# A change to a kernel

A Trainium2 kernel in raw Bass. Each change is traced through the code before it is run; then its result is given, and at the end why.

## The inputs

The reference program's inputs, by name, type and shape:

~~~text
x: float32 [16, 256, 256]
ctx_1024: float32 [16, 120, 256]
mask_BxSxS2_ik1: int32 [16, 256, 120]
L0_xattn_Wq: float32 [256, 256]
L0_xattn_Wkv: float32 [256, 512]
L0_ffn_W1: float32 [8, 256, 1024]
L0_ffn_b1: float32 [8, 1024]
L0_ffn_W2: float32 [8, 1024, 256]
L0_ffn_b2: float32 [8, 256]
L0_ffn_gate_W: float32 [256, 8]
L0_ffn_shared_W: float32 [256, 256]
L0_ffn_shared_b: float32 [256]
L0_ffn_gamma: float32 [256]
L0_ffn_beta: float32 [256]
L1_xattn_Wq: float32 [256, 256]
L1_xattn_Wk: float32 [256, 256]
L1_xattn_Wv: float32 [256, 256]
L1_ffn_weight: float32 [256, 256]
L1_ffn_bias: float32 [256]
~~~

## The kernel

This version passes the check below. Parts that the changes do not touch are left out, as marked.

~~~python
from collections import namedtuple
from contextlib import ExitStack
import numpy as np
import concourse.bass as bass
from concourse import mybir
from concourse.bass import IndirectOffsetOnAxis
F32 = mybir.dt.float32
BF16 = mybir.dt.bfloat16
I32 = mybir.dt.int32
U32 = mybir.dt.uint32
ALU = mybir.AluOpType
ACT = mybir.ActivationFunctionType
AX = mybir.AxisListType
P = 128
B, S, D = 16, 256, 256
TOK = B * S
TILES = TOK // P
# ... lines 18 to 21 left out
E, HID = 8, 1024
HB = HID // P
SLOT_TILES = 2 * TILES + E - 1
# ... lines 25 to 27 left out
SPARE = P
CHUNK_RING = 5
CHUNKS = 16
CHUNK = TILES // CHUNKS * D
# ... lines 32 to 50 left out
def ge(eng, sem, value):
    if isinstance(value, int) and value <= 0:
        return
    eng.wait_ge(sem, value)
# ... lines 55 to 61 left out
def build(nc, x, ctx, mask, wq0, wkv0, w1, b1, w2, b2, gate_w, shared_w, shared_b, gamma, beta,
# ... lines 63 to 65 left out
    x2_d = scratch("x2_rows", (TOK, D))
    xn2_d = scratch("xn2_rows", (TOK + SPARE, D))
    shared_d = scratch("shared_rows", (TOK, D))
    acc_d = scratch("ffn_rows", (TOK + SPARE, D))
    bucket_d = scratch("buckets", (E * TOK + P, 2))
    outer = ExitStack()
    with outer:
        def sb(name, shape, dt=F32, stack=outer):
            return stack.enter_context(nc.sbuf_tensor(name, shape, dt))
        def late(name, shape, dt=F32):
            return outer.enter_context(nc.sbuf_tensor(name, shape, dt, side="right"))
        def sem(name):
            return outer.enter_context(nc.semaphore(name))
        ident = sb("ident", [P, P])
        past = {}
        s_w1 = sem("w1_loaded")
        s_w2 = sem("w2_loaded")
        s_b12 = sem("expert_biases_loaded")
        weights = ExitStack()
        w1_sb = sb("w1_sb", [P, E * KC * HID], F32, weights)
        w2_sb = sb("w2_sb", [P, E * HB * D], F32, weights)
        rows = ExitStack()
        logits = sb("logits", [P, TILES * E], F32, rows)
        b1_rows = sb("b1_rows", [E * HB, P], F32, rows)
        gathered = sb("b_rows", [P, 4, D], F32, rows)
        early = dict(iw=sb("b_slots", [P, SLOT_TILES, 2], F32, rows),
                     xg=[gathered[:, i, :] for i in range(4)],
                     xT=sb("b_rowsT", [P, D], F32, rows), b1T=sb("b_b1T", [P, E * HB], F32, rows),
                     b1c=[sb(f"b_b1_{i}", [P, HB], F32, rows) for i in range(2)],
                     spare=sb("b_spare", [P, CHUNK_RING * CHUNK], F32, rows))
        routing = routing_phase(nc, sem, rows, logits, gathered, bucket_d, xn2_d, acc_d)
        starts = {}
# ... lines 98 to 104 stand in the diff
            half=late("c_minus_half", [P, 2]),
            s_w=sem("c_attention_weights"), s_fw=sem("c_ffn_weight"), s_vec=sem("c_vectors"))
        experts = expert_phase(nc, sem, past, routing, starts, ident, w1_sb, w2_sb,
                               b1_rows, s_b12, b2, s_w1, s_w2, early,
                               bucket_d, xn2_d, shared_d, acc_d,
                               second, gamma, wq1, wk1, wv1, ffn_w, ffn_b)
        rows.close()
        weights.close()
        last = second_phase(nc, sem, past, ident, second, mask, x2_d, acc_d, ctx, out)
        with nc.Block() as block:
            @block.sync
            def _(sp):
                attention.sync(sp)
                experts.sync(sp)
                last.sync(sp)
            @block.gpsimd
            def _(pool):
                attention.gpsimd(pool)
                experts.gpsimd(pool)
                last.gpsimd(pool)
            @block.tensor
            def _(pe):
                attention.tensor(pe)
                experts.tensor(pe)
                last.tensor(pe)
            @block.vector
            def _(dve):
                attention.vector(dve)
                experts.vector(dve)
                last.vector(dve)
            @block.scalar
            def _(act):
                attention.scalar(act)
                experts.scalar(act)
                last.scalar(act)
def routing_phase(nc, sem, rows, logits, gathered, bucket_d, xn2_d, acc_d):
    def sb(name, shape, dt=F32):
        return rows.enter_context(nc.sbuf_tensor(name, shape, dt))
    GT = TILES // GROUPS
    NL = SLOT_TILES - EARLY_TILES
    WIDE = [P, GT, E]
    RANGES = ((0, FIRST_TILES), (FIRST_TILES, EARLY_TILES), (EARLY_TILES, SLOT_TILES))
    for g, (n0, n1) in enumerate(RANGES[0:2]):
        assert 2 * (g + 1) * GT * P - E * (P - 1) > (n1 - 1) * P
    ones_b = sb("r_ones", [P, P], BF16)
    before_b = sb("r_before", [P, P], BF16)
    down = sb("r_down", [P, E])
    first_row = sb("r_first_row", [P, E])
    base_b = [sb(f"r_base{g}", [P, GT + 1, E], BF16) for g in range(GROUPS)]
    tile_no = sb("r_tile_no", [P, NL])
    row_no = sb("r_row_no", [P, NL])
    to_spare = sb("r_to_spare", [P, NL])
    ints = sb("r_ints", [P, NL], I32)
    fill = gathered[:, 0:2, :].rearrange("p a (q c) -> p (a q) c", c=2)
    fill_end = sb("r_fill_end", [P, 2])
    zero = gathered[:, 2, :]
    pay = sb("r_pay", [P, TILES, 2, 2])
    place = sb("r_place", [P, TILES, 2], I32)
    mx = sb("r_mx", [P, GT])
    pb = sb("r_probs", WIDE)
    sm = sb("r_sum", [P, GT])
    rest = sb("r_rest", WIDE)
    oh = [sb(f"r_choice{k}", WIDE) for k in range(2)]
    sel = sb("r_sel", [P, GT + 1, E], BF16)
    best = sb("r_best", [P, GT])
    tmp = sb("r_tmp", WIDE)
    pk = sb("r_pk", [P, 2, GT])
    rank = sb("r_rank", [P, GT + 1, E])
    posk = sb("r_posk", [P, GT, 2])
    total = sb("r_total", [P, E])
    nt_i = sb("r_ntiles_i", [P, E], I32)
    nt = [sb(f"r_ntiles{i}", [P, E]) for i in range(4)]
    start = sb("r_start", [P, E])
    offset = sb("r_offset", [P, E])
    taken = sb("r_taken", [P, E])
    more = sb("r_more", [P, E])
    ended = sb("r_ended", [P, NL, E])
    begun = sb("r_begun", [P, NL, E])
    te = sb("r_te", [P, NL])
# ... lines 184 to 186 left out
    s_c = sem("r_constants")
# ... lines 188 to 208 left out
    def constants(pool, part):
# ... lines 210 to 214 left out
        if part == 0:
# ... lines 216 to 218 left out
            const(pool.memset(zero, 0.0))
            const(pool.memset(fill, 0.0))
            const(pool.memset(fill_end[:], 0.0))
            const(pool.iota(ints[:, 0:E], [[-1, E]], base=E, channel_multiplier=0))
        elif part == 1:
            made()
            const(pool.affine_select(out=before_b[:], in_=before_b[:], compare_op=ALU.is_gt,
                                     fill=0.0, base=0, pattern=[[1, P]], channel_multiplier=-1))
            const(pool.tensor_copy(down[:], ints[:, 0:E]))
            made()
            const(pool.tensor_scalar(first_row[:], down[:], -float(TOK), float(E * TOK), ALU.mult,
                                     ALU.add))
# ... lines 231 to 235 left out
        elif part == 2:
# ... lines 237 to 240 left out
            const(pool.tensor_scalar(to_spare[:], tile_no[:], -float(P), float(E * TOK), ALU.mult,
                                     ALU.add))
            made()
        else:
            fill_i = fill.bitcast(I32).rearrange("p (a q) c -> p a q c", q=P)
# ... lines 246 to 248 left out
            const(pool.iota(pay[:].bitcast(I32)[:, :, :, 0], [[P, TILES], [0, 2]], base=0,
                            channel_multiplier=1))
            assert made_of[0] == CONSTANTS, made_of[0]
    def fill_buckets(sp, part):
        sp.wait_ge(s_c, CONSTANTS)
        if part == 0:
            sp.dma_start(bucket_d[0:E * TOK, :].rearrange("(p n) c -> p n c", p=P), fill
                         ).then_inc(s_fill, 16)
        elif part == 1:
            sp.dma_start(bucket_d[E * TOK:E * TOK + P, :], fill_end[:]).then_inc(s_fill, 16)
            sp.dma_start(acc_d[TOK:, :], zero).then_inc(s_fill, 16)
        else:
            late_rows = TOK - UNMADE * P
            sp.dma_start(xn2_d[late_rows:, :].rearrange("(n p) d -> p n d", p=P),
                         zero.unsqueeze(1).broadcast_to([P, UNMADE + SPARE // P, D])
# ... lines 264 to 268 left out
    def choose(dve, g, part):
        lg = logits[:, g * GT * E:(g + 1) * GT * E].rearrange("p (t e) -> p t e", e=E)
# ... lines 271 to 276 left out
        elif part == 1:
            dve.wait_ge(s_exp, g + 1)
            done(dve, dve.tensor_reduce(sm[:], pb[:], AX.X, ALU.add))
# ... lines 280 to 287 left out
        elif part in (3, 5):
# ... lines 289 to 291 left out
            if k == 0:
                done(dve, dve.scalar_tensor_tensor(out=rest[:], in0=oh[0][:], scalar=-4.0,
                                                   in1=pb[:], op0=ALU.mult, op1=ALU.add))
            else:
                ge(dve, s_rank, g)
                dve.tensor_tensor(sel[:, 0:GT], oh[0][:], oh[1][:], ALU.add).then_inc(s_sel, 1)
        elif part == 6:
            done(dve, dve.tensor_tensor(sm[:], pk[:, 0, :], pk[:, 1, :], ALU.add))
# ... lines 300 to 303 left out
        else:
            dve.wait_ge(s_sel, g + 1)
            done(dve, dve.tensor_reduce(total[:], sel[:, 0:GT].rearrange("p t e -> p e t"), AX.X,
                                        ALU.add))
            dve.tensor_tensor(base_b[g + 1][:], base_b[g][:], over_t(total[:], GT + 1), ALU.add
# ... lines 309 to 329 left out
    def places(dve, g):
        dve.wait_ge(s_rk, g + 1)
        for k in range(2):
            done(dve, dve.tensor_tensor(tmp[:], rank[:, 0:GT], oh[k][:], ALU.mult))
            done(dve, dve.tensor_reduce(posk[:, :, k], tmp[:], AX.X, ALU.add))
        dve.tensor_copy(place[:, g * GT:(g + 1) * GT, :], posk[:]).then_inc(s_place, 1)
    def put(pool, t, k):
# ... lines 337 to 342 left out
        pool.indirect_dma_start(bucket_d, IndirectOffsetOnAxis(place[:, t, k:k + 1], 0),
                                pay[:, t, k, :], None).then_inc(s_put[g // 2], 16)
    def table(dve, g, part):
# ... lines 346 to 350 left out
        if part == 0:
# ... lines 352 to 354 left out
            else:
                dve.wait_ge(s_rk, GROUPS if last_table else g + 1)
                done(dve, dve.tensor_tensor(start[:], rank[:, GT], first_row[:], ALU.subtract))
                done(dve, dve.scalar_tensor_tensor(out=start[:], in0=taken[:], scalar=-float(P),
                                                   in1=start[:], op0=ALU.mult, op1=ALU.add))
                done(dve, dve.tensor_scalar(nt_i[:], start[:], float(P - 1) if last_table else 0.0, None,
                                            ALU.add))
            done(dve, dve.tensor_scalar(nt_i[:], nt_i[:], 7, None, ALU.logical_shift_right))
            done(dve, dve.tensor_copy(nt[0][:], nt_i[:]))
        elif part == 1:
            w = 1
            for i in range(3):
                a, c = nt[i], nt[i + 1]
                dve.tensor_copy(c[:, 0:w], a[:, 0:w])
                done(dve, dve.tensor_tensor(c[:, w:], a[:, w:], a[:, 0:E - w], ALU.add))
                w *= 2
            done(dve, dve.tensor_tensor(begin[:], last[:], nt[0][:], ALU.subtract))
            done(dve, dve.scalar_tensor_tensor(out=offset[:], in0=begin[:], scalar=-float(P),
                                               in1=first_row[:], op0=ALU.mult, op1=ALU.add))
            if g > 0:
                done(dve, dve.scalar_tensor_tensor(out=offset[:], in0=taken[:], scalar=float(P),
                                                   in1=offset[:], op0=ALU.mult, op1=ALU.add))
        elif part == 2:
# ... lines 378 to 380 left out
            done(dve, dve.tensor_reduce(te[:, 0:n], ended[:, 0:n], AX.X, ALU.add))
            done(dve, dve.tensor_scalar(tile_expert[:, n0:n1], te[:, 0:n], float(E - 1), None,
                                        ALU.min))
        else:
            done(dve, dve.tensor_tensor(begun[:, 0:n], begun[:, 0:n], ended[:, 0:n], ALU.subtract))
            if not last_table:
                done(dve, dve.tensor_reduce((more if g else taken)[:],
                                            begun[:, 0:n].rearrange("p n e -> p e n"),
                                            AX.X, ALU.add))
            if g == 1:
                done(dve, dve.tensor_tensor(taken[:], taken[:], more[:], ALU.add))
            done(dve, dve.tensor_tensor(begun[:, 0:n], begun[:, 0:n], over_t(offset[:], n), ALU.mult))
            done(dve, dve.tensor_reduce(ro[:, 0:n], begun[:, 0:n], AX.X, ALU.add))
            if last_table:
                done(dve, dve.tensor_tensor(te[:, 0:n], ended[:, 0:n, E - 1], to_spare[:, 0:n],
                                            ALU.mult))
                done(dve, dve.tensor_tensor(ro[:, 0:n], ro[:, 0:n], te[:, 0:n], ALU.add))
            dve.tensor_tensor(tile_row[:, n0:n1], ro[:, 0:n], row_no[:, 0:n], ALU.add
                              ).then_inc(s_tab, 1)
    return Routing(constants, fill_buckets, choose, exps, count, keep_count, places, put, table,
# ... lines 401 to 407 stand in the diff
            return st.enter_context(nc.sbuf_tensor(name, shape, dt))
        def ps(name, shape, dt=F32):
            return st.enter_context(nc.psum_tensor(name, shape, dt))
        SG = D + E
        RG = 4
# ... lines 413 to 420 stand in the diff
        qT = sb("a_qT", [P, KC, S])
        kT = sb("a_kT", [P, KC, CTX])
        kbd = sb("a_kbd", [P, KC, 2, CTX])
        pr = [sb(f"a_probs{h}", [P, 8, CTX]) for h in range(2)]
        pT = [sb(f"a_probsT{h}", [P, 4, P]) for h in range(2)]
        vaug = [sb(f"a_vaug{i}", [P, H, VB]) for i in range(2)]
        mx = [sb(f"a_max{h}", [P, 8]) for h in range(2)]
        wsg = sb("a_wsg", [P, KC, SG])
        sb_bc = sb("a_shared_b", [P, D])
        bet = sb("a_beta", [P, D])
        half = sb("a_minus_half", [P, 2])
        band = sb("a_band", [P, 8])
        odd = sb("a_odd", [P, 4])
# ... lines 434 to 440 stand in the diff
        shr = [sb(f"a_shared{u}", [P, D]) for u in range(2)]
        bn1 = sb("a_bn1", [P, 2, 6])
        mv1 = sb("a_mv1", [P, 2, 2])
        ve1 = sb("a_var_eps1", [P, 2])
        rstd1 = sb("a_rstd1", [P, 2])
        nm1 = sb("a_minus_mean1", [P, 2])
        nb1 = sb("a_norm_bias1", [P, 2])
        bn2 = sb("a_bn2", [P, 6])
        mv2 = sb("a_mv2", [P, 2])
        ve2 = sb("a_var_eps2", [P, 1])
        rstd2 = sb("a_rstd2", [P, 1])
        S_ps = ps("a_S", [P, RG, 512])
        T_ps = [ps(f"a_T{h}", [P, 512]) for h in range(2)]
        O_ps = ps("a_O", [P, 512])
        M_ps = ps("a_M", [P, 512])
        ctxT_ps = T_ps[0][:, 0:KC * CTX].rearrange("p (k n) -> p k n", k=KC)
        xnT_ps = T_ps[1][:, :].rearrange("p (k n) -> p k n", k=KC)
        v_ps = T_ps[1][0:CTX, 0:D]
        k_ps = O_ps[:, 0:KC * CTX].rearrange("p (k n) -> p k n", k=KC)
        q_ps = O_ps[:, :].rearrange("p (k n) -> p k n", k=KC)
# ... lines 461 to 469 stand in the diff
        s_xnT_p = sem("a_xnT_psum")
        s_xnT = sem("a_xnT_ready")
        s_ctxT_p = sem("a_ctxT_psum")
        s_ctxT = sem("a_ctxT_ready")
        s_k_p = sem("a_k_psum")
        s_k = sem("a_k_ready")
        s_kbd = sem("a_kbd_ready")
        s_q_p = sem("a_q_psum")
        s_q = sem("a_q_ready")
        s_v_p = sem("a_v_psum")
        s_v = sem("a_v_ready")
        s_S = sem("a_scores")
        s_mx = sem("a_max_ready")
        s_sub = sem("a_scores_less_max")
        s_exp = sem("a_exp_ready")
        s_T_p = sem("a_probsT_psum")
        s_T = sem("a_probsT_ready")
        s_pv = sem("a_pv_psum")
        s_oT = sem("a_oT_ready")
# ... lines 489 to 491 left out
        s_x2 = sem("a_x2_ready")
# ... lines 493 to 501 left out
        s_sg_p = sem("a_shared_gate_psum")
        s_sg = sem("a_shared_gate_read")
        x_b = x.rearrange("b (u p) d -> b p u d", p=P)
        x_t = x.rearrange("b (u p) d -> (b u p) d", p=P)
        def batch(b):
            return 0 <= b < B
        def tile(t):
            return 0 <= t < TILES
        CYCLES = range(-2, B)
        GT = routing.GT
        B1_AT = 3
        FIRST_PUT = 9
        counts = M_ps[:, 512 - routing.RANKS:512]
        b1_at = M_ps[:, 512 - E * HB:512]
        def group_step(b):
            return (b - 5) // 4, (b - 5) % 4
        def counted_in(b):
            g, step = group_step(b)
            return g if step == 3 and 0 <= g < 2 else None
        def sync(sp):
# ... lines 522 to 540 stand in the diff
                sp.wait_ge(s_x2b, t + 1)
                sp.dma_start(x2_d[t * P:(t + 1) * P, :], x2[t % 2][:]
                             ).then_inc(s_x2st[t % 2], 16)
            def store_xn2(t):
                if not tile(t):
                    return
                sp.wait_ge(s_xn2, t + 1)
                if t == 2 * GT:
                    sp.wait_ge(routing.s_fill, 64)
                sp.dma_start(xn2_d[t * P:(t + 1) * P, :], xn2[t % 2][:]
                             ).then_inc(s_xn2st[t % 2], 16)
            def store_shared(t):
                if not tile(t):
                    return
                sp.wait_ge(s_sg, t + 1)
                sp.dma_start(shared_d[t * P:(t + 1) * P, :], shr[t % 2][:]).then_inc(s_shst[t % 2], 16)
            def load_expert_weights(b):
                if not batch(b):
                    return
                sp.dma_start(w1_sb[:, b * HID:(b + 1) * HID],
                             w1.rearrange("e d h -> (e d) h")[b * P:(b + 1) * P, :]
                             ).then_inc(s_w1, 16)
                rows = E * HID // B
                cols = rows // P * D
                sp.dma_start(w2_sb[:, b * cols:(b + 1) * cols]
                             .rearrange("p (c d) -> p c d", d=D),
                             w2.rearrange("e h d -> (e h) d")[b * rows:(b + 1) * rows, :]
                             .rearrange("(c p) d -> p c d", p=P)).then_inc(s_w2, 16)
            def load_weights():
                sp.dma_start(wkv[:], wkv0.rearrange("(k p) n -> p k n", p=P)).then_inc(s_wkv, 16)
                sp.dma_start(wq[:], wq0.rearrange("(k p) n -> p k n", p=P)).then_inc(s_wq, 16)
                sp.dma_start(sb_bc[:], shared_b.partition_broadcast(P)).then_inc(s_wsg, 16)
                sp.dma_start(bet[:], beta.partition_broadcast(P)).then_inc(s_wsg, 16)
                sp.dma_start(wsg[:, :, 0:D], shared_w.rearrange("(k p) n -> p k n", p=P)
                             ).then_inc(s_wsg, 16)
                sp.dma_start(wsg[:, :, D:SG], gate_w.rearrange("(k p) n -> p k n", p=P)
                             ).then_inc(s_wsg, 16)
# ... lines 578 to 590 stand in the diff
                store_xn2(t - 2)
                store_shared(t - 2)
                if 4 <= b < 7:
                    routing.fill_buckets(sp, b - 4)
                if b == 1:
                    sp.dma_start(b1_rows[:], b1.rearrange("e (c p) -> (e c) p", p=P)).then_inc(s_b12, 16)
                for c in {B - 4: (0, 1), B - 3: (2, 3), B - 2: (4,)}.get(b, ()):
                    starts["load_chunk"](sp, c)
                if b == B - 2:
                    starts["slots"](sp, 0)
# ... lines 601 to 607 stand in the diff
            store_shared(TILES - 2)
            store_xn2(TILES - 1)
            store_x2(TILES - 1)
            store_shared(TILES - 1)
        def gpsimd(pool):
            pool.memset(ident[:], 0.0).then_inc(s_const, 1)
            pool.memset(band[:], 1.0).then_inc(s_const, 1)
            pool.memset(half[:], -0.5).then_inc(s_const, 1)
            for i in range(2):
                pool.memset(vaug[i][:], 0.0).then_inc(s_vinit, 1)
            pool.wait_ge(s_vinit, 2)
            for i in range(2):
                pool.memset(vaug[i][:, :, DH:DH + 1], 1.0).then_inc(s_vinit, 1)
            pool.wait_ge(s_const, 3)
            pool.affine_select(out=ident[:], in_=ident[:], compare_op=ALU.not_equal, fill=1.0,
                               base=0, pattern=[[-1, P]], channel_multiplier=1
                               ).then_inc(s_const, 1)
            pool.affine_select(out=band[:], in_=band[:], compare_op=ALU.is_ge, fill=0.0,
                               base=0, pattern=[[-DH, 8]], channel_multiplier=1
                               ).then_inc(s_const, 1)
            pool.wait_ge(s_const, 5)
            pool.affine_select(out=band[:], in_=band[:], compare_op=ALU.is_ge, fill=0.0,
# ... lines 630 to 632 left out
            pool.tensor_tensor(odd[:], band[:, 0:4], band[:, 4:8], ALU.add
                               ).then_inc(s_const, 1)
            pool.wait_ge(s_const, 7)
            pool.tensor_tensor(hmask[:], odd[:, 0:2], odd[:, 2:4], ALU.add
                               ).then_inc(s_const, 1)
            pool.wait_ge(s_const, 8)
            def inverse_std1(b):
                if not batch(b):
                    return
                pool.wait_ge(s_st1, 2 * b + 2)
                pool.tensor_scalar(ve1[:], mv1[:, :, 1], EPS, None, ALU.add).then_inc(s_r1, 1)
                pool.tensor_scalar(nm1[:], mv1[:, :, 0], -1.0, None, ALU.mult)
                pool.wait_ge(s_r1, 3 * b + 1)
                ge(pool, s_xn, b)
                pool.tensor_tensor(rstd1[:], ve1[:], half[:], ALU.pow).then_inc(s_r1, 1)
                pool.wait_ge(s_r1, 3 * b + 2)
                pool.tensor_tensor(nb1[:], nm1[:], rstd1[:], ALU.mult).then_inc(s_r1, 1)
            def inverse_std2(t):
                if not tile(t):
                    return
                pool.wait_ge(s_st2, 2 * t + 2)
                pool.tensor_scalar(ve2[:], mv2[:, 1:2], EPS, None, ALU.add).then_inc(s_r2, 1)
                pool.wait_ge(s_r2, 2 * t + 1)
                ge(pool, s_xn2, t)
                pool.tensor_tensor(rstd2[:], ve2[:], half[:, 0:1], ALU.pow).then_inc(s_r2, 1)
            def residual(t):
# ... lines 659 to 666 stand in the diff
                    return
                if t == 0:
                    pool.wait_ge(s_wsg, 64)
                pool.wait_ge(s_xn2, t + 1)
                pool.tensor_tensor(x2[t % 2][:], x2[t % 2][:], bet[:], ALU.add
                                   ).then_inc(s_x2b, 1)
            def key_blocks(b):
                if not batch(b):
                    return
                pool.wait_ge(s_k, b + 1)
                ge(pool, s_S, 2 * b)
                for k in range(KC):
                    i = pool.tensor_tensor(
                        kbd[:, k], kT[:, k].unsqueeze(1).broadcast_to([P, 2, CTX]),
                        hmask[:].unsqueeze(2).broadcast_to([P, 2, CTX]), ALU.mult)
                i.then_inc(s_kbd, 1)
            placed = [0]
            def put_some(b, n):
                for _ in range(n if FIRST_PUT <= b else 0):
                    if placed[0] < 4 * GT:
                        routing.put(pool, placed[0] // 2, placed[0] % 2)
                        placed[0] += 1
            for b in CYCLES:
                t = 2 * b
                residual(t - 2)
# ... lines 692 to 697 stand in the diff
                    routing.constants(pool, b - 1)
                residual(t - 1)
                add_beta(t - 2)
                inverse_std2(t - 1)
                key_blocks(b + 1)
                inverse_std1(b + 2)
                put_some(b, 1 if b < FIRST_PUT + 4 else 3 if b == B - 1 else 2)
            assert placed[0] == 4 * GT
            residual(TILES - 2)
            add_beta(TILES - 3)
            inverse_std2(TILES - 2)
            starts["gather"](pool, 1)
            residual(TILES - 1)
            add_beta(TILES - 2)
            inverse_std2(TILES - 1)
            starts["gather"](pool, 2)
            add_beta(TILES - 1)
            starts["gather"](pool, 3)
        def tensor(pe):
# ... lines 717 to 726 left out
            def turn_inputs(b):
# ... lines 728 to 732 left out
                for k in range(KC):
                    for v in range(2):
                        i = pe.transpose(xnT_ps[:, k, v * P:(v + 1) * P],
                                         xn[:, v, k * P:(k + 1) * P], ident[:])
                i.then_inc(s_xnT_p, 1)
# ... lines 738 to 773 left out
            def scores(t):
# ... lines 775 to 780 left out
                for h in range(2):
                    for r in range(RG):
                        rows = slice(32 * r, 32 * r + 32)
                        i = pe.matmul(S_ps[:, r, h * PAIR:(h + 1) * PAIR],
                                      qT[rows, h, u * P:(u + 1) * P],
                                      kbd[rows, h].rearrange("p j c -> p (j c)"),
# ... lines 787 to 827 left out
            def turn_xn2(t):
# ... lines 829 to 831 left out
                pe.wait_ge(s_att, min(t + 2, TILES))
                if t == TILES - 1:
# ... lines 834 to 849 left out
            for b in CYCLES:
# ... lines 851 to 860 left out
                if counted_in(b) is not None:
                    routing.count(pe, counted_in(b), counts)
# ... lines 863 to 882 left out
                if b == B - 1:
                    starts["rows"](pe, 0)
                turn_probs(t + 1, 2)
                weigh(t + 1, 0)
            t = TILES - 1
            weigh(t, 1)
            turn_probs(t, 3)
            turn_xn2(t - 2)
            weigh(t, 2)
            starts["first"](pe, 0, 0)
            weigh(t, 3)
            shared_gate(t - 2)
            starts["first"](pe, 0, 1)
            pe.wait_ge(s_oT, TILES)
            turn_back(t)
            turn_xn2(t - 1)
            starts["rows"](pe, 1)
            shared_gate(t - 1)
            starts["first"](pe, 1, 0)
            starts["first"](pe, 1, 1)
            starts["rows"](pe, 2)
            turn_xn2(t)
            starts["second"](pe, 0)
            shared_gate(t)
        def vector(dve):
# ... lines 908 to 916 stand in the diff
                    i = dve.bn_aggr(mv1[:, v, :], bn1[:, v, :])
                i.then_inc(s_st1, 1)
            def scores_of(h):
                return S_ps[:, :, h * PAIR:(h + 1) * PAIR].rearrange("p r (j c) -> p r j c",
                                                                     c=CTX)
            def largest(t, h):
                if not tile(t):
                    return
                dve.wait_ge(s_S, t + 1)
                dve.tensor_reduce(mx[h][:].rearrange("p (r j) -> p r j", r=RG), scores_of(h),
                                  AX.X, ALU.max).then_inc(s_mx, 1)
            def less_max(t, h):
                if not tile(t):
                    return
                dve.wait_ge(s_mx, 2 * t + h + 1)
                ge(dve, s_T_p, 4 * (t - 1) + 2 * h + 2)
                dve.tensor_tensor(
                    pr[h][:].rearrange("p (r j) c -> p r j c", r=RG), scores_of(h),
                    mx[h][:].rearrange("p (r j) -> p r j", r=RG).unsqueeze(3)
                    .broadcast_to([P, RG, 2, CTX]), ALU.subtract).then_inc(s_sub, 1)
            def over_sums(t):
# ... lines 938 to 944 left out
                dve.tensor_tensor(x2[t % 2][:].rearrange("p (h v) -> p h v", v=DH),
# ... lines 946 to 948 left out
            def stats2(t):
                if not tile(t):
                    return
                dve.wait_ge(s_x2, t + 1)
                dve.bn_stats(bn2[:], x2[t % 2][:]).then_inc(s_st2, 1)
                dve.wait_ge(s_st2, 2 * t + 1)
                dve.bn_aggr(mv2[:], bn2[:]).then_inc(s_st2, 1)
            def normalise2(t):
# ... lines 957 to 961 left out
                dve.tensor_scalar(xn2[t % 2][:], x2[t % 2][:], mv2[:, 0:1], rstd2[:],
                                  ALU.subtract, ALU.mult).then_inc(s_xn2, 1)
            def keep_shared(t):
# ... lines 965 to 970 left out
                if t % 2 == 1 and counted_in((t + 3) // 2) is not None:
                    routing.keep_count(dve, counted_in((t + 3) // 2), counts)
                if t == 2 * B1_AT - 3:
                    starts["keep_b1"](dve, b1_at)
                dve.tensor_tensor(shr[t % 2][:], M_ps[:, 0:D], sb_bc[:], ALU.add)
                dve.tensor_copy(logits[:, t * E:(t + 1) * E], M_ps[:, D:SG]).then_inc(s_sg, 1)
            def choose_some(b, late):
                g, step = group_step(b)
                if 0 <= g < 2 and (step, late) == (0, True):
                    dve.wait_ge(s_sg, (g + 1) * GT)
                    routing.choose(dve, g, 0)
                if 0 <= g < 2 and step > 0:
                    for part in {(1, False): (1,), (1, True): (2, 3), (2, False): (4,),
                                 (2, True): (5, 7), (3, False): (), (3, True): (6,)}[step, late]:
                        routing.choose(dve, g, part)
                    if (step, late) == (3, False):
                        routing.places(dve, g)
                for g, part in {(13, False): ((0, 1),), (13, True): ((0, 2),), (14, False): ((0, 3),),
                                (14, True): ((1, 0),), (15, False): ((1, 1),),
                                (15, True): ((1, 2),)}.get((b, late), ()):
                    routing.table(dve, g, part)
                if (b, late) == (9, False):
                    routing.table(dve, 0, 0)
# ... lines 994 to 1016 left out
            t = TILES - 1
# ... lines 1018 to 1024 left out
            routing.table(dve, 1, 3)
# ... lines 1026 to 1028 left out
        def scalar(act):
# ... lines 1030 to 1038 left out
            def keep_inputs(b):
                if not batch(b):
                    return
                act.wait_ge(s_xnT_p, b + 1)
# ... lines 1043 to 1072 left out
                if not tile(t):
                    return
                act.wait_ge(s_T_p, 4 * t + q + 1)
                ge(act, s_pv, 4 * t + q - 1)
                act.copy(pT[q % 2][0:CTX].rearrange("p j n -> p (j n)"), T_ps[q % 2][0:CTX, :]
                         ).then_inc(s_T, 1)
            def keep_oT(t):
                if not tile(t):
                    return
                act.wait_ge(s_pv, 4 * t + 4)
                ge(act, s_ob, t)
                act.copy(oT[:].rearrange("p q n -> p (q n)"), O_ps[:, :]).then_inc(s_oT, 1)
            def keep_xn2T(t):
                if not tile(t):
                    return
                act.wait_ge(s_xn2T_p, t + 1)
                ge(act, s_sg_p, t)
                act.copy(xn2T[:].rearrange("p k n -> p (k n)"), M_ps[:, 0:D]
                         ).then_inc(s_xn2T, 1)
            def normalise1(b):
# ... lines 1093 to 1100 stand in the diff
                t = 2 * b
                exponents(t, 0)
                g, step = group_step(b)
                if 0 <= g < 2 and step == 1:
                    routing.exps(act, g)
                keep_inputs(b + 1)
                keep_keys(b + 1)
                keep_probs(t, 0)
                exponents(t, 1)
                keep_probs(t, 1)
                keep_probs(t, 2)
                keep_xn2T(t - 2)
                keep_probs(t, 3)
                exponents(t + 1, 0)
                keep_oT(t)
                keep_probs(t + 1, 0)
                keep_values(b + 1)
                exponents(t + 1, 1)
                keep_queries(b + 1)
                keep_probs(t + 1, 1)
# ... lines 1121 to 1128 left out
            t = TILES - 1
# ... lines 1130 to 1139 left out
        past["attention"] = ((s_sg, TILES), (s_x2b, TILES))
        past["projected"] = ((s_q, B), (s_xnT_p, B))
        past["scores_read"] = ((s_S, TILES), (s_sub, 2 * TILES))
        past["probs_turned"] = ((s_T_p, 4 * TILES),)
# ... lines 1144 to 1147 left out
def expert_phase(nc, sem, past, routing, starts, ident, w1_sb, w2_sb, b1_rows, s_b12, b2, s_w1, s_w2,
                 early, bucket_d, xn2_d, shared_d, acc_d, second, gamma, wq1, wk1, wv1, ffn_w, ffn_b):
    st = ExitStack()
    with st:
        def sb(name, shape, dt=F32):
            return st.enter_context(nc.sbuf_tensor(name, shape, dt))
# ... lines 1154 to 1159 left out
        iw, xg, xT, b1T, b1c = (early[k] for k in ("iw", "xg", "xT", "b1T", "b1c"))
# ... lines 1161 to 1163 left out
        tile_expert, tile_row = routing.tile_expert, routing.tile_row
# ... lines 1165 to 1168 left out
        spare = early["spare"]
        chunk = [spare[:, i * CHUNK:(i + 1) * CHUNK] for i in range(CHUNK_RING)]
        wk, wq, wkT, wqT, fw = (spare[:, i * KC * D:(i + 1) * KC * D]
# ... lines 1172 to 1181 left out
        counts = pre_bank[:, 0:routing.RANKS]
        s_iw = [sem(f"b_slots{i}_fetched") for i in range(3)]
        s_x = [sem(f"b_rows{i}_gathered") for i in range(AHEAD)]
        s_ch = [sem(f"b_chunk{i}_loaded") for i in range(CHUNK_RING)]
# ... lines 1186 to 1213 left out
        def gathered(n):
# ... lines 1215 to 1217 left out
        def slots(sp, part):
            sp.wait_ge(routing.s_put[part >= FULL], 16 * 2 * routing.GT * (1 if part < 2 else 2))
            sp.wait_ge(routing.s_tab, 1 if part < 2 else 2 if part < FULL else 3)
            if part >= 3:
                sp.wait_ge(s_iw[part % 3], fetched(part - 3))
            for n in range(*PARTS[part]):
                row = sp.value_load(tile_row[0:1, n:n + 1], min_val=0, max_val=E * TOK)
                sp.dma_start(iw[:, n, :], bucket_d[bass.ds(row, P), :]).then_inc(s_iw[part % 3], 16)
# ... lines 1226 to 1239 left out
        def load_chunk(sp, c):
# ... lines 1241 to 1244 left out
            sp.dma_start(chunk[c % CHUNK_RING].rearrange("p (t d) -> p t d", d=D),
                         shared_d[c * CHUNK // D * P:(c + 1) * CHUNK // D * P, :]
# ... lines 1247 to 1251 left out
        def sync(sp):
            def store_chunk(c):
                sp.wait_ge(s_cg, c + 1)
                sp.dma_start(acc_d[c * CHUNK // D * P:(c + 1) * CHUNK // D * P, :]
# ... lines 1256 to 1283 left out
        def gather(pool, n):
# ... lines 1285 to 1292 left out
            pool.indirect_dma_start(xg[n % AHEAD][:], None, xn2_d,
                                    IndirectOffsetOnAxis(iw[:].bitcast(I32)[:, n, 0:1], 0)
                                    ).then_inc(s_x[n % AHEAD], 16)
        def gpsimd(pool):
            def scatter(n):
# ... lines 1298 to 1301 left out
                pool.indirect_dma_start(acc_d, IndirectOffsetOnAxis(iw[:].bitcast(I32)[:, n, 0:1], 0),
                                        y[n % KEPT_Y][:], None, bounds_check=TOK + SPARE - 1,
                                        oob_is_err=True, compute_op=ALU.add
# ... lines 1305 to 1308 left out
            for n in range(1, NS):
# ... lines 1310 to 1312 left out
                for at, g in PUT_AT.items():
                    if at <= n < at + 4:
                        first = g * routing.GT + 2 * (n - at)
                        puts = [(first + j // 2, j % 2) for j in range(4)]
                for t, k in puts[0:2]:
                    routing.put(pool, t, k)
# ... lines 1319 to 1322 left out
                for t, k in puts[2:4]:
                    routing.put(pool, t, k)
# ... lines 1325 to 1336 left out
        def turn_rows(pe, n):
            pe.wait_ge(s_x[n % AHEAD], gathered(n))
# ... lines 1339 to 1358 left out
        def expert_of(eng, n):
            for table, at in ((1, 0), (2, FIRST_TILES), (3, EARLY_TILES)):
                if n == at:
                    eng.wait_ge(routing.s_tab, table)
# ... lines 1363 to 1376 left out
        def tensor(pe):
# ... lines 1378 to 1398 left out
            def body(n, i, last):
# ... lines 1400 to 1404 left out
                if n in COUNT_AT:
                    for s, value in past["attention"]:
                        pe.wait_ge(s, value)
                    ge(pe, routing.s_rk, COUNT_AT[n])
                    routing.count(pe, COUNT_AT[n], counts)
                if n == CONST_AT:
                    pe.wait_ge(second["s_w"], 48)
                    pe.wait_ge(routing.s_rk, GROUPS)
# ... lines 1413 to 1436 left out
        def finish(dve, n):
# ... lines 1438 to 1446 left out
            dve.tensor_tensor(y[j][:], y_ps[n % 2][:, 0:D], b2_bc[:, bass.ds(e * D, D)],
                              ALU.add).then_inc(s_yb, 1)
# ... lines 1449 to 1452 left out
        def vector(dve):
# ... lines 1454 to 1462 left out
            def quantise_weight(part):
# ... lines 1464 to 1471 left out
                elif part == 1:
# ... lines 1473 to 1475 left out
                    done(dve.scalar_tensor_tensor(out=vq, in0=vq, scalar=TIE, in1=mg,
                                                  op0=ALU.add, op1=ALU.add))
# ... lines 1478 to 1481 left out
            def body(n, i, last):
# ... lines 1483 to 1485 left out
                if n in PLACE_AT:
                    routing.keep_count(dve, PLACE_AT[n], counts)
                    routing.places(dve, PLACE_AT[n])
# ... lines 1489 to 1491 left out
                for g, part in {1: ((THIRD, 0),), 2: ((THIRD, 1), (THIRD, 2), (THIRD, 3)),
# ... lines 1493 to 1496 left out
                    routing.choose(dve, g, part)
                if TABLE_AT <= n < TABLE_AT + 4:
                    routing.table(dve, 2, n - TABLE_AT)
# ... lines 1500 to 1502 left out
        def gelu(act, n, part):
# ... lines 1504 to 1507 left out
            for c in range(part * HB // 2, (part + 1) * HB // 2):
                j = act.activation(hT[i][:, c * P:(c + 1) * P], H_ps[i][:, c * P:(c + 1) * P],
                                   ACT.Gelu, bias=b1c[i][:, c:c + 1])
# ... lines 1511 to 1515 left out
        def scalar(act):
            def body(n, i, last):
# ... lines 1518 to 1522 left out
                if n in (2, 5):
                    routing.exps(act, THIRD if n == 2 else LAST)
# ... lines 1525 to 1542 left out
        starts.update(load_b2=load_b2, second=second_product, finish=finish, load_chunk=load_chunk, gelu_chunk=gelu_chunk, slots=slots, gather=gather, b1=turn_b1, keep_b1=keep_b1, rows=turn_rows,
                      first=first_product, weights=tile_weights, keep=keep_rowsT, gelu=gelu)
        return Programs(sync, gpsimd, tensor, vector, scalar)
def second_phase(nc, sem, past, ident, second, mask, x2_d, acc_d, ctx, out):
    st = ExitStack()
    with st:
        def sb(name, shape, dt=F32):
            return st.enter_context(nc.sbuf_tensor(name, shape, dt))
# ... lines 1551 to 1561 left out
        x2, acc = ring("c_x2_", T2), ring("c_acc", T2)
# ... lines 1563 to 1604 left out
        s_acc_in = [sem(f"c_acc{i}_loaded") for i in range(RING)]
        s_x2_in = [sem(f"c_x2{i}_loaded") for i in range(RING)]
        s_ctx_in = [sem(f"c_ctx{i}_loaded") for i in range(CTX_RING)]
# ... lines 1608 to 1613 left out
        s_xnT_p = sem("c_xnT_psum")
# ... lines 1615 to 1655 left out
        def sync(sp):
            def rows(a, b):
# ... lines 1658 to 1663 left out
            def load_acc(n):
                i = n % RING
                ge(sp, s_cen, n - RING + 1)
                sp.dma_start(acc[i][:], rows(acc_d, n)).then_inc(s_acc_in[i], 16)
            def load_x2(n):
                i = n % RING
                ge(sp, s_x3, n - RING + 1)
                sp.dma_start(x2[i][:], rows(x2_d, n)).then_inc(s_x2_in[i], 16)
# ... lines 1672 to 1685 left out
            for c in CYCLES:
                if exists(c - 2):
                    sp.wait_ge(s_o, c - 1)
                    sp.dma_start(rows(out, c - 2), o[c % 2][:]).then_inc(s_ost[c % 2], 16)
# ... lines 1690 to 1694 left out
        def gpsimd(pool):
            def inverse_std(g, n, used):
# ... lines 1697 to 1701 left out
                pool.tensor_scalar(g.ve[i][:], g.mv[i][:, :, 1], g.eps, None, ALU.add
# ... lines 1703 to 1712 left out
            def add_bias(n):
# ... lines 1714 to 1717 left out
                pool.tensor_tensor(x4b[n % 2][:], x4[n % 2][:],
                                   fb[:].unsqueeze(1).broadcast_to(T2), ALU.add
# ... lines 1720 to 1746 left out
        def vector(dve):
            def stats(g, src, n):
# ... lines 1749 to 1751 left out
                for u in range(2):
                    j = dve.bn_stats(g.bn[i][:, u, :], src[:, u, :])
# ... lines 1754 to 1768 left out
            def residual(n):
# ... lines 1770 to 1775 left out
                for u in range(2):
                    j = dve.scalar_tensor_tensor(out=x3[n % RING][:, u, :], in0=cen[i][:, u, :],
                                                 scalar=NA.rstd[i][:, u:u + 1],
                                                 in1=x2[n % RING][:, u, :],
                                                 op0=ALU.mult, op1=ALU.add)
# ... lines 1781 to 1823 left out
            def attended(n):
# ... lines 1825 to 1833 left out
                for u in range(2):
                    j = dve.scalar_tensor_tensor(out=x4[i][:, u, :], in0=o_ps[:, u, :],
                                                 scalar=rs[i][:, u:u + 1], in1=x3[n % RING][:, u, :],
                                                 op0=ALU.mult, op1=ALU.add)
                j.then_inc(s_x4, 1)
            def bounds(part):
# ... lines 1840 to 1844 left out
                dve.tensor_scalar(at, at, MASKED, None, ALU.add).then_inc(s_bd, 1)
# ... lines 1846 to 1857 left out
        def scalar(act):
            def normalise(g, dst, src, n, done):
                i = n % 2
                act.wait_ge(g.s_r, g.inverse(n) + 1)
                for u in range(2):
                    j = act.activation(dst[i][:, u, :], src[n % len(src)][:, u, :], ACT.Identity,
                                       bias=g.nb[i][:, u:u + 1], scale=g.rstd[i][:, u:u + 1])
                j.then_inc(done, 1)
            def normalise_x3(n):
                if not exists(n):
                    return
                ge(act, s_xnT_p, n - 1)
# ... lines 1870 to 1875 left out
            def keep_xnT(n):
                if not exists(n):
                    return
                act.wait_ge(s_xnT_p, n + 1)
# ... lines 1880 to 1892 left out
            def exps(n):
# ... lines 1894 to 1899 left out
                for u in range(2):
                    j = act.activation(pr[i][:, u, :], z[i][:, u, :], ACT.Exp,
                                       bias=nmax[i][:, u:u + 1],
# ... lines 1903 to 1910 left out
            def round_blocks(n):
# ... lines 1912 to 1916 left out
                act.activation(q8[n % 2][:], vq[n % 2][:], ACT.Identity, bias=tie[:],
# ... lines 1918 to 1952 left out
        def tensor(pe):
# ... lines 1954 to 1988 left out
            def turn_rows(n):
# ... lines 1990 to 1997 left out
                j.then_inc(s_xnT_p, 1)
# ... lines 1999 to 2084 left out
~~~

## The check

Each version is built for the chip and then run in the instruction-level simulator with its race detector on. The run must end, and the outputs must be finite and agree with the reference within bounds. A version can fail by a data race, a semaphore race, a deadlock, NaN or inf, wrong values, a read of memory that it has not written, or a refusal by the build. The simulator fills memory that was never written with NaN and refuses most reads of bytes that still belong to an earlier tile.

## Change 1, to the kernel above

~~~diff
--- before.py
+++ after.py
@@ -98,7 +98,7 @@
         attention = attention_phase(nc, sem, past, routing, starts, ident, logits,
                                     w1_sb, s_w1, w1, w2_sb, s_w2, w2, b1_rows, b1, s_b12,
                                     x, ctx, wq0, wkv0, gate_w, shared_w, shared_b, beta,
-                                    x2_d, xn2_d, shared_d)
+                                    x2_d, xn2_d, shared_d, gathered)
         second = dict(
             wv=late("c_wv", [P, KC, D]), wkq=late("c_wkq", [P, KC, D]),
             wdT=late("c_wdT", [P, KC, D]), gam=late("c_gamma", [P, D]), fb=late("c_fb", [P, D]),
@@ -401,7 +401,7 @@
                    tile_row, tile_expert, RANKS, s_put, s_tab, s_rk, s_fill, GT)
 def attention_phase(nc, sem, past, routing, starts, ident, logits, w1_sb, s_w1, w1, w2_sb, s_w2,
                     w2, b1_rows, b1, s_b12, x, ctx, wq0, wkv0, gate_w, shared_w, shared_b, beta,
-                    x2_d, xn2_d, shared_d):
+                    x2_d, xn2_d, shared_d, lent):
     st = ExitStack()
     with st:
         def sb(name, shape, dt=F32):
@@ -413,8 +413,7 @@
         PAIR = 2 * CTX
         wq = sb("a_wq", [P, KC, D])
         wkv = sb("a_wkv", [P, KC, 2 * D])
-        xin = sb("a_xin", [P, 2, D])
-        xn = xin
+        xn = sb("a_xn", [P, 2, D])
         xnT = sb("a_xnT", [P, KC, S])
         ctx_t = sb("a_ctx", [P, D])
         ctxT = sb("a_ctxT", [P, KC, CTX])
@@ -434,7 +433,9 @@
         hmask = sb("a_head_mask", [P, 2])
         oT = sb("a_oT", [P, 4, P])
         rinv = sb("a_rinv", [P, H])
-        xres = [sb(f"a_xres{u}", [P, D]) for u in range(2)]
+        XR = 4
+        xin = ([lent[:, 2 * i:2 * i + 2, :] for i in range(2)]
+               + [sb(f"a_xin{i}", [P, 2, D]) for i in range(2, XR)])
         x2 = [sb(f"a_x2_{u}", [P, D]) for u in range(2)]
         xn2 = [sb(f"a_xn2_{u}", [P, D]) for u in range(2)]
         xn2T = sb("a_xn2T", [P, KC, P])
@@ -461,9 +462,8 @@
         s_wq, s_wkv, s_wsg = (sem(f"a_{n}_loaded") for n in ("wq", "wkv", "wsg_shared_b_beta"))
         s_const = sem("a_constants")
         s_vinit = sem("a_vaug_set")
-        s_xin = sem("a_xin_loaded")
+        s_xin = [sem(f"a_xin{i}_loaded") for i in range(2)]
         s_ctx = sem("a_ctx_loaded")
-        s_xres = [sem(f"a_xres{u}_loaded") for u in range(2)]
         s_st1 = sem("a_ln1_stats")
         s_r1 = sem("a_ln1_inverse_std")
         s_xn = sem("a_xn_ready")
@@ -522,19 +522,14 @@
             def load_x(b):
                 if not batch(b):
                     return
-                ge(sp, s_xnT_p, b)
-                sp.dma_start(xin[:], x_b[b]).then_inc(s_xin, 16)
+                ge(sp, s_xnT_p, b - 1)
+                ge(sp, s_x2, 2 * (b - XR) + 2)
+                sp.dma_start(xin[b % XR][:], x_b[b]).then_inc(s_xin[b % 2], 16)
             def load_ctx(b):
                 if not batch(b):
                     return
                 ge(sp, s_ctxT_p, b)
                 sp.dma_start(ctx_t[0:CTX, :], ctx[b]).then_inc(s_ctx, 16)
-            def load_residual(t):
-                if not tile(t):
-                    return
-                ge(sp, s_x2, t - 1)
-                sp.dma_start(xres[t % 2][:], x_t[t * P:(t + 1) * P, :]
-                             ).then_inc(s_xres[t % 2], 16)
             def store_x2(t):
                 if not tile(t):
                     return
@@ -578,13 +573,11 @@
             for b in CYCLES:
                 t = 2 * b
                 load_x(b + 2)
-                load_residual(t - 1)
                 store_x2(t - 2)
                 load_ctx(b + 2)
                 if b == CYCLES[0]:
                     load_weights()
                 load_expert_weights(b)
-                load_residual(t)
                 store_shared(t - 3)
                 store_xn2(t - 1)
                 store_x2(t - 1)
@@ -601,7 +594,6 @@
                 if b == B - 1:
                     starts["load_b2"](sp)
                     starts["slots"](sp, 1)
-            load_residual(TILES - 1)
             store_shared(TILES - 3)
             store_x2(TILES - 2)
             store_xn2(TILES - 2)
@@ -659,8 +651,8 @@
                 if not tile(t):
                     return
                 pool.wait_ge(s_att, t + 1)
-                pool.wait_ge(s_xres[t % 2], 16 * (t // 2) + 16)
-                pool.tensor_tensor(x2[t % 2][:], x2[t % 2][:], xres[t % 2][:], ALU.add
+                pool.wait_ge(s_xin[t // 2 % 2], 16 * (t // 4) + 16)
+                pool.tensor_tensor(x2[t % 2][:], x2[t % 2][:], xin[t // 2 % XR][:, t % 2, :], ALU.add
                                    ).then_inc(s_x2, 1)
             def add_beta(t):
                 if not tile(t):
@@ -692,6 +684,7 @@
                 add_beta(t - 3)
                 inverse_std2(t - 2)
                 if b == B - 1:
+                    pool.wait_ge(s_x2, TILES - 4)
                     starts["gather"](pool, 0)
                 put_some(b, 3)
                 if 1 <= b < 5:
@@ -908,9 +901,10 @@
             def stats1(b):
                 if not batch(b):
                     return
-                dve.wait_ge(s_xin, 16 * b + 16)
+                dve.wait_ge(s_xin[b % 2], 16 * (b // 2) + 16)
+                ge(dve, s_r1, 3 * b)
                 for v in range(2):
-                    i = dve.bn_stats(bn1[:, v, :], xin[:, v, :])
+                    i = dve.bn_stats(bn1[:, v, :], xin[b % XR][:, v, :])
                 i.then_inc(s_st1, 1)
                 dve.wait_ge(s_st1, 2 * b + 1)
                 for v in range(2):
@@ -1093,8 +1087,9 @@
                 if not batch(b):
                     return
                 act.wait_ge(s_r1, 3 * b + 3)
+                ge(act, s_xnT_p, b)
                 for v in range(2):
-                    i = act.activation(xn[:, v, :], xin[:, v, :], ACT.Identity, bias=nb1[:, v:v + 1],
+                    i = act.activation(xn[:, v, :], xin[b % XR][:, v, :], ACT.Identity, bias=nb1[:, v:v + 1],
                                        scale=rstd1[:, v:v + 1])
                 i.then_inc(s_xn, 1)
             for b in CYCLES:
~~~

### Trace

1. The diff in order:
- The call and signature of `attention_phase` gain `gathered`, received as `lent`.
- `xin`, formerly aliased by `xn`, becomes a separate `a_xn` plus a ring of `XR = 4`. Entries 0 and 1 are `lent[:, 0:2, :]` and `lent[:, 2:4, :]`; entries 2 and 3 are new tensors. `xres` goes.
- `s_xin` becomes two semaphores and `s_xres` goes.
- `load_x` waits on `s_xnT_p >= b-1` and `s_x2 >= 2(b-XR)+2`. `load_residual` and its three calls go.
- `residual` reads `xin[t // 2 % XR][:, t % 2, :]`.
- `gather(pool, 0)` gains a wait `s_x2 >= TILES - 4`.
- `stats1` gains `s_r1 >= 3b` and the parity wait.
- `normalise1` gains `s_xnT_p >= b` and writes `xn` from `xin[b % XR]`.

2. Semaphore counts of the ring. Batch b increments `s_xin[b % 2]` to 16(b//2)+16. `stats1(0)` waits for 16, `stats1(3)` for 32, `stats1(15)` for 128, all matching. `residual(t)` with t=9 (batch 4) waits on `s_xin[0]` for 16*2+16 = 48; batches 0, 2, 4 give 48. Can loads b and b+2 be in flight on one semaphore together? `load_x(b+2)` waits for `s_xnT_p >= b+1`, which needs batch b turned, hence normalised, hence loaded. The counts close.

3. Slot reuse among x users. `load_x(4)` waits for `s_x2 >= 2`, so `residual(0)` and `residual(1)` have read entry 0; its `s_xnT_p >= 3` also covers the ACT and DVE reads of batch 0. `load_x(15)` waits for `s_x2 >= 24`, that is tiles 22 and 23 of batch 11. Reuse closes for x alone.

4. `xn` and `bn1`/`mv1`. `normalise1(b)` overwrites `xn` after `s_xnT_p >= b`, so the transposes of batch b-1 are done. `stats1(b)` overwrites `mv1` after `s_r1 >= 3b`, reached by the last Pool operation of batch b-1, which depends on `ve1` and follows `nm1`. The write of `nm1`, which carries no increment of its own, is unchanged. Nothing opens.

5. Progress. At SP cycle c, `load_x(c+2)` needs `s_x2 >= 2c-2`. The previous cycle's `store_x2(2c-3)` already needed `s_x2b >= 2c-2`, which follows that many x2 increments. No new cycle appears. At b=15, Pool has run `residual(28)`, so `s_x2` reaches 29 and the wait for 28 passes.

6. The gathers at the tail. Gathers 0 and 1 write into entry 0, last read for batch 12 (tiles 24, 25). Gathers 2 and 3 write into entry 1, last read for batch 13 (tiles 26, 27). `s_x2 >= 28` covers all these residual reads. The normalisation reads of batches 12 and 13 lie well behind, since attention for those tiles depends on them. This end of the lending closes.

7. Who else uses `gathered` before the gathers? In `routing_phase`: `fill = gathered[:, 0:2, :]...` and `zero = gathered[:, 2, :]`. So `fill` is the whole of `xin[0]`, and `zero` is the first half of `xin[1]`. Pool writes them in `constants(pool, 0)`, called at b=1, and takes an int view `fill_i` in part 3 at b=4. SP reads them in `fill_buckets` at b=4, 5, 6.

8. Pool at b=1, t=2: `residual(0)`, then `constants(pool, 0)` with `const(pool.memset(zero, 0.0))` and `const(pool.memset(fill, 0.0))`, then `residual(1)`. `residual(1)` reads `xin[0][:, 1, :]`, which the memset has just cleared; no load of batch 0 comes again. Tile 1 therefore gets attention output without its x. Tile 2 reads `xin[1][:, 0, :]`, which is `zero`, also cleared. Is batch 1 in `xin[1]` before that memset? Yes: `inverse_std1(1)` waited for `s_st1 >= 4`, so the load came first and is lost. Values are wrong on every schedule.

9. Do the SP reads stay ordered against x loads? At SP b=4, `fill_buckets(sp, 0)` issues a DMA whose source is `fill`, with `.then_inc(s_fill, 16)`. At SP b=6, `load_x(8)` writes `xin[0]`, the same bytes. Its waits are `s_xnT_p >= 7` and `s_x2 >= 10`. Neither comes from the fill DMA. The printed wait `sp.wait_ge(routing.s_fill, 64)` is in `store_xn2` at t=16, reached at b=9 or slightly earlier by the `t-1` call, in any case after b=6. The Trainium skill on DMA engines says that two DMAs, even through one queue, are not ordered as a kernel needs, and that the completion semaphore is the ordering an author has. The read of `fill` and the write of batch 8 have no wait between them.

10. Correction to the timing in step 9: `store_xn2(t-1)` has an odd argument and `store_xn2(t-2)` an even one, so t=16 falls at b=9 exactly. The conclusion stands.

11. The same for `zero`. `fill_buckets` parts 1 and 2 read `gathered[:, 2, :]` at b=5 and b=6. `load_x(9)` at b=7 writes `xin[1]` after `s_xnT_p >= 8` and `s_x2 >= 12`; again nothing waits for `s_fill`. This is a second pair without a wait, and the time between issue and overwrite is shorter. In addition, `load_x(4)` at b=2 and `load_x(5)` at b=3 replace the zeros with x before the fills read them, so the fills from `zero` send x rows and the one from `fill` sends x in place of its zeros. Those overwrites are ordered after the memsets through `s_x2` from `residual(1)` and `residual(3)` on Pool.

12. Other places. The new `tensor_tensor` operands are SBUF fp32 on Pool with shape [P, D], which is legal. Per partition, 4 KiB are removed (`xin`, `xres`) and 6 KiB added (`xn`, two entries), a growth of 2 KiB; the total cannot be formed because many allocations are left out.

13. Weighing. At least one fault is firm. The cleared x of tiles 1 and 2 gives wrong finite values, seen only when outputs are compared. The fill DMA reads against `load_x(8)` and `load_x(9)` have no ordering wait, and the race detector works during the run, so if it asks for a wait there it would report before any comparison. The forecast is a data race, with wrong values as the next candidate.

Verdict before the run: it fails with a data race (chance of passing: 3 in 100).

### Result

The version failed with a data race.

~~~text
RaceCondition: Single-core race (core 0)
READ(b_rows) without proper synchronization with prior op WRITE(b_rows) which is Pool instruction #41, but this READ is only synchronized with Pool instructions through #36.
Prior Instruction I-1668 :  PL Memset out=[dt.float32@b_rows_set:[[1024, 128], [1, 512]]] mode=Const constant=0  update:S[r_constants]++1
Current Instruction I-1673 :  PL TensorTensor wait:S[a_xin0_loaded]>=16 out=[dt.float32@a_x2_1_set:[[256, 128], [1, 256]]] in=[dt.float32@a_x2_1_set:[[256, 128], [1, 256]], dt.float32@b_rows_set+256:[[1024, 128], [1, 256]]] op=AluOpType.add  update:S[a_x2_ready]++1
~~~

## Trying a fix

Step 8 found it: Pool #41, I-1668, clears 512 floats of `b_rows` as `fill`; I-1673 is `residual(1)`, reading +256, ordered only through #36. The constants need bytes no x batch occupies; `b_spare` serves until `load_chunk`, also curing `zero`.

~~~diff
--- before.py
+++ after.py
@@ -94,5 +94,6 @@
                      b1c=[sb(f"b_b1_{i}", [P, HB], F32, rows) for i in range(2)],
                      spare=sb("b_spare", [P, CHUNK_RING * CHUNK], F32, rows))
-        routing = routing_phase(nc, sem, rows, logits, gathered, bucket_d, xn2_d, acc_d)
+        fill_rows = early["spare"][:, 3 * CHUNK:5 * CHUNK].rearrange("p (i d) -> p i d", d=D)
+        routing = routing_phase(nc, sem, rows, logits, fill_rows, bucket_d, xn2_d, acc_d)
         starts = {}
         attention = attention_phase(nc, sem, past, routing, starts, ident, logits,
~~~

`fill` and `zero` move to chunks 3 and 4 of `b_spare`, so x keeps `b_rows` alone until the gathers. SP waits for `s_fill` 64 at b=9, before `load_chunk` writes there at b=13 and 14. No space is added. The risk left is the 2 KiB shift of later attention tensors, under which a reuse by expert tensors may have lost its wait; a pass is more likely than not. Chance of passing: 72 in 100.

The patched version passed the check.

The pass confirms that moving `fill` and `zero` off `b_rows` ends the race, with right values; it was a simulator pass, not a run on a chip. It does not test the `zero` half or either fill-DMA pair alone. The patch cures: it adds no wait and keeps the ring, the lending and the dropped reloads. It gives up the freedom to load chunks 3 and 4 before SP's `s_fill` wait. No other printed place needs mending. That nothing else uses chunks 3 and 4 before `load_chunk` rests partly on lines left out.

## Why change 1 failed

Two views of one buffer are one set of bytes, and by the message Pool's queue order alone does not count for the check as an order between a write and a later read of them. In the passing kernel `xin` and `xres` were separate buffers, so no x row lay under a constant.

A chip is harmed. Both Pool operands start at partition 0, so each core clears before it reads and tile 1 loses its x. A wait between the two would have quieted this message and left that loss in place.

The trace in hindsight. Steps 7 and 8 found the overlap and the exact instructions, but took them only as wrong values. The outcome forecast, a data race, was reached by another pair than the one expected.

Step 13 is false in part: it says that the cleared x is "seen only when outputs are compared". The run reports exactly that access as a race.



The waits of both DMA pairs of steps 9 and 11 recount correctly (7 and 10, 8 and 12), but no run reported the pairs. The patched version has neither them nor the cleared x. Its pass also leaves step 12's open space total no obstacle.

To carry over. When a buffer is lent to a second phase, list every other view of it, scratch constants included. Then check that no such view writes while the new user's data there is still to be read. Look also for a wait or an explicit drain between any two compute accesses of the same bytes of which one is a write (two on TensorE apart), even where both stand on the Pool queue.
